# A change to a kernel

A Trainium2 kernel in raw Bass. Each change is traced through the code before it is run; then its result is given, and at the end why.

## The inputs

From the reference program:

~~~python
kernel_name = 'mk_hybrid_d1_jaxref_r4_18c4ee'
~~~

The reference program's inputs, by name, type and shape:

~~~text
L0_attn_a_x: float32 [16, 512, 256]
L0_attn_a_Wq: float32 [256, 256]
L0_attn_a_Wk: float32 [256, 256]
L0_attn_a_Wv: float32 [256, 256]
L0_attn_a_Wo: float32 [256, 256]
L0_attn_b_Wq: float32 [256, 256]
L0_attn_b_bq: float32 [256]
L0_attn_b_Wk: float32 [256, 256]
L0_attn_b_bk: float32 [256]
L0_attn_b_Wv: float32 [256, 256]
L0_attn_b_bv: float32 [256]
L0_attn_b_Wf: float32 [16, 256]
L0_attn_b_bf: float32 [16]
L0_attn_b_Wo: float32 [256, 256]
L0_attn_b_bo: float32 [256]
L0_ffn_router_w: float32 [64, 256]
L0_ffn_w_gate: float32 [64, 256, 192]
L0_ffn_w_up: float32 [64, 256, 192]
L0_ffn_w_down: float32 [64, 192, 256]
L0_ffn_ws_gate_up: float32 [256, 384]
L0_ffn_ws_down: float32 [192, 256]
~~~

## The kernel

This version passes the check below. Parts that the changes do not touch are left out, as marked.

~~~python
import numpy as np
def wait(eng, sem, value):
    if not isinstance(value, int) or value > 0:
        eng.wait_ge(sem, value)
def passed_by(eng, passed):
    eng.sem_inc(passed, 1)
def walk(eng, total, trip, look_back, stages):
    deepest = max(lag for lag, _ in stages)
    lead = trip * -(-(deepest + look_back) // trip)
    def step(s, k, peeled):
        for lag, stage in stages:
            if not peeled or 0 <= s - lag < total:
                stage(s - lag, (k - lag) % trip)
# ... lines 14 to 22 left out
def attention_project(nc, dram, x_in, wq, wk, wv, const, ahead):
# ... lines 24 to 28 left out
    P, D, H, DK = 128, 256, 16, 16
    TPB, TRIP = 4, 8
    S = TPB * P
    SEQS = 16
    TILES = SEQS * TPB
    HALF = DK // 2
    with ExitStack() as ctx:
        def sb(name, shape, dt=fp32):
            return ctx.enter_context(nc.sbuf_tensor("a1_" + name, shape, dt))
        def pb(name, shape, dt=fp32):
            return ctx.enter_context(nc.psum_tensor("a1_" + name, shape, dt))
        def sem(name):
            return nc.alloc_semaphore("a1_" + name)
# ... lines 42 to 44 left out
        ident = const["ident_sb"]
# ... lines 46 to 61 left out
        parts = sb("parts", [P, 2, 3, 4, S], bf16)
# ... lines 63 to 66 left out
        const_in, w_turned, w_copied, setup = sem("const_in"), sem("w_turned"), sem("w_copied"), sem("setup")
# ... lines 68 to 77 left out
        def _(sp):
# ... lines 79 to 87 left out
            def store_v(n, k):
                if k % TPB == TPB - 1:
                    sp.wait_ge(v_copied, n + 1)
                    first = (n - TPB + 1) * P
# ... lines 92 to 104 left out
        def _(pool):
# ... lines 106 to 114 left out
            def split(n, k):
                j, u = k % TPB, k % 2
                pool.wait_ge(mid_done, n + 1)
                nc.gpsimd.tensor_tensor(parts[:, k // TPB, 2, :, j * P:(j + 1) * P], rest[:, u, :].rearrange("p (g t) -> p g t", g=4), parts[:, k // TPB, 1, :, j * P:(j + 1) * P],
                                        ALU.subtract).then_inc(low_done, 1)
            def rotated(n, k):
# ... lines 121 to 123 left out
                nc.gpsimd.tensor_tensor(qk[:, u, :], rot_cos[:, u, :], rot_sin[:, u, :], ALU.add).then_inc(qk_done, 1)
            walk(pool, TILES, TRIP, TRIP, [(0, inverse_deviation), (4, rotated), (7, split)])
        @block.vector
        def _(dve):
            for i in range(6):
                dve.wait_ge(w_turned, i + 1)
                for c in range(2):
                    dst = w_qk[:, c, i * P:(i + 1) * P] if i < 4 else w_v[:, c, (i - 4) * P:(i - 3) * P]
                    last = nc.vector.tensor_copy(dst, ps_t[i % 2][:, c, :])
                last.then_inc(w_copied, 1)
# ... lines 134 to 141 left out
            def normalise(n, k):
# ... lines 143 to 145 left out
                nc.vector.tensor_scalar(xn[:, j, :], xt[:, k, :], mean_var[:, j, 0:1], rstd[:, j],
                                        ALU.subtract, ALU.mult).then_inc(xn_done, 1)
            def rotate(n, k):
# ... lines 149 to 153 left out
                heads = ps_qk[u][:].rearrange("p (h d) -> p h d", d=DK)
# ... lines 155 to 162 left out
            def remainder(n, k):
# ... lines 164 to 166 left out
                nc.vector.tensor_tensor(rest[:, u, :].rearrange("p (g t) -> p g t", g=4), ps_t[u][:], parts[:, k // TPB, 0, :, j * P:(j + 1) * P],
                                        ALU.subtract).then_inc(rest_done, 1)
            walk(dve, TILES, TRIP, TRIP, [(0, statistics), (4, rotate), (6, remainder), (1, normalise)])
        @block.scalar
        def _(act):
            for held, source in ahead:
                act.dma_start(held, source).then_inc(ahead_loaded, 16)
            def evacuate_x(n, k):
# ... lines 175 to 177 left out
                nc.scalar.activation(xnT[:, u], ps_x[:], ACT.Copy).then_inc(xnT_done, 1)
            def evacuate_v(n, k):
# ... lines 180 to 183 left out
                nc.scalar.activation(v[:, k // TPB, j, :], ps_v[u][:], ACT.Copy).then_inc(v_copied, 1)
            def high(n, k):
# ... lines 186 to 189 left out
                nc.scalar.activation(parts[:, k // TPB, 0, :, j * P:(j + 1) * P], ps_t[u][:], ACT.Copy).then_inc(high_done, 1)
            def middle(n, k):
                j, u = k % TPB, k % 2
                act.wait_ge(rest_done, n + 1)
                nc.scalar.activation(parts[:, k // TPB, 1, :, j * P:(j + 1) * P], rest[:, u, :].rearrange("p (g t) -> p g t", g=4), ACT.Copy).then_inc(mid_done, 1)
            walk(act, TILES, TRIP, TRIP, [(7, middle), (2, evacuate_x), (3, evacuate_v), (5, high)])
            act.wait_ge(ahead_loaded, 16 * len(ahead))
        @block.tensor
        def _(pe):
            pe.wait_ge(const_in, 16 * 6)
            for i in range(6):
                wait(pe, w_copied, i - 1)
                for c in range(2):
                    last = nc.tensor.transpose(ps_t[i % 2][:, c, :], w_rows[:, i, c * P:(c + 1) * P], ident[:])
                last.then_inc(w_turned, 1)
            pe.wait_ge(w_copied, 6)
            def turn_x(n, k):
# ... lines 207 to 209 left out
                for c in range(2):
                    last = nc.tensor.transpose(ps_x[:, c, :], xn[:, j, c * P:(c + 1) * P], ident[:])
                last.then_inc(x_turned, 1)
            def project(n, k):
# ... lines 214 to 218 left out
                last.then_inc(qk_projected, 1)
                wait(pe, v_copied, n - 1)
                for c in range(2):
                    last = nc.tensor.matmul(ps_v[u][:], xnT[:, u, c, :], w_v[:, c, :], start=c == 0, stop=c == 1)
                last.then_inc(v_projected, 1)
            def turn_qk(n, k):
                j, u = k % TPB, k % 2
                pe.wait_ge(qk_done, n + 1)
                wait(pe, rest_done, n - 1)
                for g in range(4):
                    last = nc.tensor.transpose(ps_t[u][:, g, :], qk[:, u, g * P:(g + 1) * P], ident[:])
                last.then_inc(qk_turned, 1)
            walk(pe, TILES, TRIP, TRIP, [(2, turn_x), (3, project), (5, turn_qk)])
def attention_mix(nc, dram, x_in, x_out, const):
    import concourse.bass as bass
    from concourse import mybir
    from contextlib import ExitStack
    fp32, bf16 = mybir.dt.float32, mybir.dt.bfloat16
# ... lines 237 to 252 stand in the diff
        def pb(name, shape, dt=fp32):
            return ctx.enter_context(nc.psum_tensor("a2_" + name, shape, dt))
        def sem(name):
            return nc.alloc_semaphore("a2_" + name)
        woT = sb("woT", [P, 2, D])
        ident, wo_rows = const["ident_sb"], const["wo_rows"]
        qs = [sb(f"qs{u}", [P, H, S], bf16) for u in range(2)]
        ks = [sb(f"ks{u}", [P, H, S], bf16) for u in range(2)]
# ... lines 261 to 383 stand in the diff
        def _(pe):
# ... lines 385 to 556 stand in the diff
    fp32, bf16 = mybir.dt.float32, mybir.dt.bfloat16
    ALU, ACT, AX = mybir.AluOpType, mybir.ActivationFunctionType, mybir.AxisListType
    P, D, T, E, SF, CAP = 128, 256, 8192, 64, 192, 128
    SR = SF - P
    TILES, TPR = T // P, 4
    ROUNDS, S = TILES // TPR, TPR * P
    XB, RB, HELD = 3, 4, 4
    XT = 10
    MARK = -1e30
    GROUP = 4
    GROUPS = E // GROUP
    slots, slots_f = const["slots"], const["slots_f"]
    L_NORM, L_LOGITS, L_GATE = 1, 2, 3
    EARLY = ROUNDS // 2
    COUNTED = ROUNDS + L_GATE
    ASSIGN = [COUNTED + k // 2 for k in range(GROUPS)]
    def shared_at(r):
        return 2 * r + 2 if r < EARLY else r + EARLY + 2
    STEPS = shared_at(ROUNDS - 1) + 3
    with ExitStack() as ctx:
        def sb(name, shape, dt=fp32):
            return ctx.enter_context(nc.sbuf_tensor(f"{tag}f_" + name, shape, dt))
        def pb(name, shape, dt=fp32):
            return ctx.enter_context(nc.psum_tensor(f"{tag}f_" + name, shape, dt))
        def sem(name):
            return nc.alloc_semaphore(f"{tag}f_" + name)
        w_gu, w_d = const["ws_gate_up_sb"], const["ws_down_sb"]
        ident, rw_rows, spare_row = const["ident_sb"], const["rw_rows"], const["spare_row_sb"]
# ... lines 585 to 598 left out
        row = sb("row", [P, RB, TPR, D + E])
        x_turned = sb("x_turned", [P, 2, XT * S])
# ... lines 601 to 605 left out
        total = sb("total", [P, 2, TPR, 1])
# ... lines 607 to 610 left out
        count = sb("count", [P, E])
        number = sb("number", [P, E])
        empty = sb("empty", [P, E])
        act_g = sb("act_g", [P, 2, 2, S])
        hT = sb("hT", [P, 2, 2, S])
        xr = sb("xr", [P, 2, TPR, D])
        xo = sb("xo", [P, 2, TPR, D])
        ps_x = pb("ps_x", [P, 2, 2 * P])
        ps_l = pb("ps_l", [P, TPR * P])
        ps_c = pb("ps_c", [P, TPR * P])
        ps_h = [pb(f"ps_h{i}", [P, S]) for i in range(3)]
        ps_d = [pb(f"ps_d{q}", [P, 2, D]) for q in range(2)]
        setup, w_turned, w_copied, pad_stored = (sem(n) for n in ("setup", "w_turned", "w_copied", "pad_stored"))
        x_loaded = [sem(f"x_loaded{k}") for k in range(XB)]
        xr_loaded = [sem(f"xr_loaded{k}") for k in range(2)]
        row_stored = [sem(f"row_stored{k}") for k in range(RB)]
        stored = [sem(f"stored{k}") for k in range(2)]
        (stats_done, mv_done, ve_done, rstd_done, xn_done, x_was_turned, x_kept, logits_ready, top8_done, logit_done, exp_done, chosen_done,
# ... lines 629 to 634 left out
        gated, silu_done, h_done, down_done, down_copied, added = (sem(n) for n in (
# ... lines 636 to 646 left out
        def _(sp):
# ... lines 648 to 650 left out
            def load_residual(r):
                wait(sp, stored[r % 2], 16 * (r // 2))
                sp.dma_start(xr[:, r % 2], rounds_of(x_in, r)).then_inc(xr_loaded[r % 2], 16)
            def store_rows(s):
                sp.wait_ge(gate_done, s + 1)
                sp.dma_start(rounds_of(dram["rows"], s), row[:, s % RB]).then_inc(row_stored[s % RB], 16)
            def store(r):
                sp.wait_ge(added, 2 * (r + 1))
                sp.dma_start(rounds_of(x_out, r), xo[:, r % 2]).then_inc(stored[r % 2], 16)
# ... lines 660 to 662 left out
            sp.dma_start(dram["rows"][T:T + P, :], zeros[:]).then_inc(pad_stored, 16)
# ... lines 664 to 676 left out
        def _(pool):
# ... lines 678 to 701 left out
            def add(r):
                pool.wait_ge(xr_loaded[r % 2], 16 * (r // 2 + 1))
                for q in range(2):
                    half = xo[:, r % 2, 2 * q:2 * q + 2, :]
# ... lines 706 to 709 left out
        def _(dve):
# ... lines 711 to 727 left out
            def normalise(s):
# ... lines 729 to 742 left out
            def shift(s):
# ... lines 744 to 764 left out
            def reach(k):
                dve.wait_ge(counted, 1)
                heads = slice(GROUP * k, GROUP * (k + 1))
# ... lines 768 to 792 left out
        def _(act):
            def keep(q):
                def stage(s):
                    act.wait_ge(x_was_turned, 2 * s + q + 1)
                    wait(act, gated, 3 * (s - XT + 1))
                    first = (TPR * (s % XT) + 2 * q) * P
                    nc.scalar.activation(x_turned[:, :, first:first + 2 * P], ps_x[:], ACT.Copy).then_inc(x_kept, 1)
# ... lines 800 to 830 left out
                def stage(s):
                    pe.wait_ge(xn_done, TPR * s + 2 * q + 2)
                    wait(pe, x_kept, 2 * s + q)
                    for t in range(2):
                        for c in range(2):
                            last = nc.tensor.transpose(ps_x[:, c, t * P:(t + 1) * P], row[:, s % RB, 2 * q + t, c * P:(c + 1) * P], ident[:])
                    last.then_inc(x_was_turned, 1)
# ... lines 838 to 914 left out
    P, D, T, E, F = 128, 256, 8192, 64, 192
    PAIRS, C = E // 2, 2
# ... lines 917 to 919 left out
    slots, slots_f = const["slots"], const["slots_f"]
    L_SAME, L_TURN, L_GU, L_TURN_H, L_DOWN, L_SCATTER = 2, 3, 4, 5, 6, 7
    with ExitStack() as ctx:
        def sb(name, shape, dt=fp32):
            return ctx.enter_context(nc.sbuf_tensor(f"{tag}e_" + name, shape, dt))
        def pb(name, shape, dt=fp32):
            return ctx.enter_context(nc.psum_tensor(f"{tag}e_" + name, shape, dt))
        def sem(name):
            return nc.alloc_semaphore(f"{tag}e_" + name)
        ident, spare_row = const["ident_sb"], const["spare_row_sb"]
# ... lines 930 to 1034 left out
                def stage(i):
                    act.wait_ge(h_ready, 2 * i + j + 1)
                    wait(act, h_done, 2 * (i - 2) + j + 1)
                    nc.scalar.activation(act_g[:, i % 2, j, :], ps_h[j][:, 0, :], ACT.Silu).then_inc(silu_done, 1)
# ... lines 1039 to 1064 left out
                def stage(i):
                    e = 2 * i + j
                    dve.wait_ge(silu_done, e + 1)
                    wait(dve, h_turned, i - 1)
                    nc.vector.scalar_tensor_tensor(h[:, i % 2, j, :], act_g[:, i % 2, j, :], xg[:, i % XB, j, D + e:D + e + 1], ps_h[j][:, 1, :],
                                                   ALU.mult, ALU.mult).then_inc(h_done, 1)
# ... lines 1071 to 1081 left out
    ALU, ACT, AX = mybir.AluOpType, mybir.ActivationFunctionType, mybir.AxisListType
    P, D, H, DK, B = 128, 256, 16, 16, 8
# ... lines 1084 to 1086 left out
    VW = 2 * DK
# ... lines 1088 to 1092 left out
    L_NORM, L_TURN, L_VF, L_LOGS, L_FEED, L_PHI, L_UPTO, L_EXPAND, L_S, L_PV, L_OUT, L_ADD = 1, 2, 3, 4, 6, 7, 8, 10, 11, 12, 13, 14
# ... lines 1094 to 1096 left out
        def sb(name, shape, dt=fp32):
            return ctx.enter_context(nc.sbuf_tensor("b_" + name, shape, dt))
        def pb(name, shape, dt=fp32):
            return ctx.enter_context(nc.psum_tensor("b_" + name, shape, dt))
        def sem(name):
            return nc.alloc_semaphore("b_" + name)
# ... lines 1103 to 1107 left out
        ident = const["ident_sb"]
# ... lines 1109 to 1144 left out
        spread = sb("spread", [P, 2, H, STEPS, COLS])
        weight = sb("weight", [P, 2, H, P])
        o_sb = sb("o_sb", [P, 2, 4 * P])
        den = sb("den", [P, 2, H])
        att = sb("att", [P, 2, D])
        attT = sb("attT", [P, 2, 2, P])
        xo = sb("xo", [P, B, D])
        ps_p = pb("ps_p", [P, SG * P])
        ps_a = pb("ps_a", [P, SG * P])
        ps_s = [pb(f"ps_s{u}", [P, HALVES, PAIR * P]) for u in range(ROWS)]
        ps_o = pb("ps_o", [P, 4, P])
        ps_w = pb("ps_w", [P, 4, P])
        setup, masks_done, w_turned, w_copied = (sem(n) for n in ("setup", "masks_done", "w_turned", "w_copied"))
        x_loaded = [sem(f"x_loaded{k}") for k in range(HOLD)]
        stored = [sem(f"stored{k}") for k in range(B)]
# ... lines 1160 to 1179 left out
            def store(n):
                sp.wait_ge(added, n + 1)
                sp.dma_start(group_rows(x_out, n), xo[:, n % B, :]).then_inc(stored[n % B], 16)
# ... lines 1183 to 1353 left out
            def copy_output(n):
                act.wait_ge(o_ready, n + 1)
                wait(act, o_turned, n - 1)
                nc.scalar.activation(o_sb[:, n % 2, :], ps_o[:].rearrange("p i a -> p (i a)"), ACT.Identity, bias=den_eps[:]).then_inc(o_copied, 1)
            def copy_att(n):
                act.wait_ge(att_turned, n + 1)
                wait(act, out_ready, n - 1)
                nc.scalar.activation(attT[:, n % 2], ps_w[:, 0:2, :], ACT.Copy).then_inc(attT_done, 1)
# ... lines 1362 to 1416 left out
            def mix_values(n):
                pe.wait_ge(weight_done, ROWS * (n + 1))
                wait(pe, o_copied, n)
                for i in range(4):
                    for j in range(4):
                        h = 4 * i + j
                        last = nc.tensor.matmul(ps_o[VW * j:VW * (j + 1), i, :], v_aug[:, n % VB, h, :], weight[:, n % 2, place(h), :], start=True, stop=True)
                last.then_inc(o_ready, 1)
# ... lines 1425 to 1430 left out
            def turn_att(n):
                pe.wait_ge(att_done, n + 1)
                for c in range(2):
                    last = nc.tensor.transpose(ps_w[:, c, :], att[:, n % 2, c * P:(c + 1) * P], ident[:])
                last.then_inc(att_turned, 1)
# ... lines 1436 to 1447 left out
    P, D, E, SF, STEPS = 128, 256, 64, 192, 16
    held, ahead = {}, []
# ... lines 1450 to 1474 left out
    for name, parts in (("b_vf", "vf"), ("b_o", "o")):
        tile, at = hold(name, [P, sum(a["L0_attn_b_b" + m].shape[0] for m in parts)]), 0
# ... lines 1477 to 1488 left out
    P, D, T, E, SEQS, S = 128, 256, 8192, 64, 16, 512
# ... lines 1490 to 1492 left out
    split = {"parts": scratch("parts", (SEQS, 12, P, S), bf16), "v": scratch("v", (T, D))}
# ... lines 1494 to 1506 left out
        held, ahead = held_constants(nc, ctx, a)
# ... lines 1508 to 1519 left out
    P, S, DK, T = 128, 512, 16, 8192
# ... lines 1521 to 1525 left out
    step, col = p // 8, p % 8
# ... lines 1527 to 1555 left out
~~~

## The check

Each version is built for the chip and then run in the instruction-level simulator with its race detector on. The run must end, and the outputs must be finite and agree with the reference within bounds. A version can fail by a data race, a semaphore race, a deadlock, NaN or inf, wrong values, a read of memory that it has not written, or a refusal by the build. The simulator fills memory that was never written with NaN and refuses most reads of bytes that still belong to an earlier tile.

## Change 1, to the kernel above

~~~diff
--- before.py
+++ after.py
@@ -237,16 +237,33 @@
     ALU, ACT, AX = mybir.AluOpType, mybir.ActivationFunctionType, mybir.AxisListType
     P, D, H, DK, S = 128, 256, 16, 16, 512
     SEQS, QT = 16, S // P
-    PERIOD = 2 * H
+    PAIRS = H // 2
+    PERIOD = 2 * PAIRS
+    TOTAL = SEQS * PAIRS
+    HALF = H // 2
+    VW = 2 * DK
     Q_PARTS = (0, 0, 1, 1, 0, 2)
     K_PARTS = (0, 1, 0, 1, 2, 0)
-    SLOTS = len(Q_PARTS)
-    K_MAX = SLOTS * DK
-    K_ALL = K_MAX + 2
-    HALF = H // 2
-    VW = 2 * DK
-    L_TURN, L_MSPLIT, L_S, L_PV, L_OCOPY, L_OTURN, L_ONORM = 1, 2, 12, 17, 18, 19, 20
-    L_ATT = L_ONORM + 1
+    MAX_SLOTS = 3
+    ROW = ((0, 16, 32, 48, 64, 80), (64, 80, 96, 0, 16, 32))
+    SHIFT_ROW = (96, 48)
+    K_ALL = (98, 112)
+    L_TURN, L_S, L_MIX, L_OCOPY, L_OTURN = 1, 6, 8, 9, 10
+    L_ATT, L_OUT, L_STORE = (10, 12), (11, 13), 14
+    def turns_in_order(order, total):
+        at, n = {}, 0
+        for s in range(total):
+            for name, lag, every, phase in order:
+                if 0 <= s - lag < TOTAL and (s - lag) % every == phase:
+                    at[name, s] = n
+                    n += 1
+        return at
+    M_RING, S_RING = 2, 3
+    M_ORDER = [("max0", 0, 1, 0), ("max1", 0, 1, 0), ("shift", L_TURN, 4, 3), ("output", L_OTURN, 2, 1), ("max2", 0, 1, 0), ("max3", 0, 1, 0),
+               ("out0", L_OUT[0], PAIRS, PAIRS - 1), ("out1", L_OUT[1], PAIRS, PAIRS - 1)]
+    S_ORDER = [(f"score{i}", L_S, 1, 0) for i in range(8)] + [(f"att{q}", L_ATT[q], PAIRS, PAIRS - 1) for q in range(2)]
+    M_AT, S_AT = turns_in_order(M_ORDER, TOTAL + 16), turns_in_order(S_ORDER, TOTAL + 16)
+    M_PERIOD, S_PERIOD = 2 * (4 * PAIRS + 2 + PAIRS // 2 + 2), 2 * (8 * PAIRS + 2)
     with ExitStack() as ctx:
         def sb(name, shape, dt=fp32):
             return ctx.enter_context(nc.sbuf_tensor("a2_" + name, shape, dt))
@@ -261,123 +278,168 @@
         vs = sb("vs", [P, QT, D])
         va = [sb(f"va{u}", [P, QT, H * VW]) for u in range(2)]
         xr = [sb(f"xr{u}", [P, QT, D]) for u in range(2)]
-        row_max = sb("row_max", [P, 2, QT, H])
-        m_parts = sb("m_parts", [HALF, 2, 2, S], bf16)
+        row_max = sb("row_max", [P, 2, QT, 2, 4])
+        high = sb("high", [P, QT, 2, 4], bf16)
+        high_low = sb("high_low", [P, QT, 2, 2, 4])
+        m_parts = sb("m_parts", [2 * HALF, 2, S], bf16)
         probs = sb("probs", [P, 2, 4, QT, S])
         o_sb = sb("o_sb", [P, 2, S])
         rden = sb("rden", [P, 2, QT, 4])
         att = sb("att", [P, 2, QT, D])
         attT = sb("attT", [P, 2, 4, P])
         xo = sb("xo", [P, 2, 2, D])
-        ps_m = [pb(f"ps_m{u}", [P, S]) for u in range(2)]
-        ps_s = [pb(f"ps_s{u}", [P, 2, S]) for u in range(2)]
+        ps_m = [pb(f"ps_m{u}", [P, 2, S]) for u in range(M_RING)]
+        ps_s = [pb(f"ps_s{u}", [P, S]) for u in range(S_RING)]
         ps_o = pb("ps_o", [P, S])
-        ps_w = pb("ps_w", [P, 4, P])
-        w_turned, w_copied, ones_set = sem("w_turned"), sem("w_copied"), sem("ones_set")
+        w_turned, w_copied = sem("w_turned"), sem("w_copied")
+        rows_set = [sem(f"rows_set{u}") for u in range(2)]
         va_zeroed, va_ones = sem("va_zeroed"), sem("va_ones")
-        qk_loaded = [[sem(f"qk_loaded{u}{f}") for f in range(2)] for u in range(2)]
+        first_loaded = [[sem(f"first_loaded{u}{f}") for f in range(2)] for u in range(2)]
+        rest_loaded = [[sem(f"rest_loaded{u}{f}") for f in range(2)] for u in range(2)]
         v_loaded, va_done, pool_passed = sem("v_loaded"), sem("va_done"), sem("pool_passed")
         xr_loaded = [sem(f"xr_loaded{u}") for u in range(2)]
         m_loaded = [sem(f"m_loaded{f}") for f in range(2)]
-        max_ready, max_done, m_turned, m_high, m_low = (sem(n) for n in ("max_ready", "max_done", "m_turned", "m_high", "m_low"))
-        s_ready, exp_done, pv_done, o_copied, o_turned, rden_done, o_normed = (sem(n) for n in (
-            "s_ready", "exp_done", "pv_done", "o_copied", "o_turned", "rden_done", "o_normed"))
-        att_turned, attT_done, projected, added = (sem(n) for n in ("att_turned", "attT_done", "projected", "added"))
+        m_filled, m_drained, s_filled, s_drained = sem("m_filled"), sem("m_drained"), sem("s_filled"), sem("s_drained")
+        high_set, high_wide, low_set = sem("high_set"), sem("high_wide"), sem("low_set")
+        pv_done, o_copied, rden_done = sem("pv_done"), sem("o_copied"), sem("rden_done")
         stored = [sem(f"stored{q}") for q in range(2)]
         block = ctx.enter_context(nc.Block())
-        class Head:
+        class Pair:
             def __init__(self, base, k):
                 self.base, self.k = base, k
-                self.h, self.u = k % H, k // H % 2
-            def count(self, per_period, extra):
-                return self.base * per_period + extra
-        def uses(step, first, period=PERIOD):
-            n = -((first - step.k) // period)
-            n = step.base * (PERIOD // period) + n
-            return min(max(0, n), SEQS * H // period) if isinstance(n, int) else n
-        def walk_heads(eng, stages):
+                self.p, self.u = k % PAIRS, k // PAIRS % 2
+            def count(self, per_pair, extra):
+                return self.base * PERIOD * per_pair + self.k * per_pair + extra
+            def ahead(self, pairs):
+                return Pair(self.base, self.k + pairs)
+        def turn_of(table, per_period, name, step):
+            if isinstance(step.base, int):
+                return table.get((name, PERIOD * step.base + step.k), -1)
+            first = table[name, PERIOD + step.k]
+            assert table[name, TOTAL - 2 * PERIOD + step.k] - first == (TOTAL // PERIOD - 3) * per_period
+            return step.base * per_period + (first - per_period)
+        def m_turn(name, step):
+            return turn_of(M_AT, M_PERIOD, name, step)
+        def s_turn(name, step):
+            return turn_of(S_AT, S_PERIOD, name, step)
+        def m_bank(name, step):
+            s = step.k if not isinstance(step.base, int) else PERIOD * step.base + step.k
+            return ps_m[M_AT[name, s if isinstance(step.base, int) else PERIOD + s] % M_RING]
+        def s_bank(name, step):
+            s = step.k if not isinstance(step.base, int) else PERIOD * step.base + step.k
+            return ps_s[S_AT[name, s if isinstance(step.base, int) else PERIOD + s] % S_RING]
+        def walk_pairs(eng, stages):
             deepest = max(lag for lag, _ in stages)
-            total = SEQS * H
             def step(base, k, peeled):
                 for lag, stage in stages:
-                    if peeled and not 0 <= PERIOD * base + k - lag < total:
+                    if peeled and not 0 <= PERIOD * base + k - lag < TOTAL:
                         continue
-                    stage(Head(base, k - lag), Head(base, k))
+                    stage(Pair(base, k - lag), Pair(base, k))
             for k in range(PERIOD):
                 step(0, k, True)
-            with eng.Fori(1, SEQS // 2) as base:
+            with eng.Fori(1, TOTAL // PERIOD) as base:
                 for k in range(PERIOD):
                     step(base, k, False)
             for k in range(deepest):
-                step(SEQS // 2, k, True)
-        A_TURN = (H - 1 + L_ATT, H - 1 + L_ATT + 8)
-        A_PROJ = (H - 1 + L_ATT + 1, H - 1 + L_ATT + 9)
-        def ps_w_free(pe, step):
-            wait(pe, m_low, uses(step, HALF - 1 + L_TURN, HALF))
-            wait(pe, o_normed, uses(step, 3 + L_OTURN, 4))
-            wait(pe, attT_done, uses(step, A_TURN[0], H) + uses(step, A_TURN[1], H))
-            wait(pe, added, uses(step, A_PROJ[0], H) + uses(step, A_PROJ[1], H))
+                step(TOTAL // PERIOD, k, True)
         @block.sync
         def _(sp):
-            def load_qk(b, u, f):
-                wait(sp, s_ready, 2 * (H * (b - 2) + HALF * (f + 1)))
-                heads = slice(f * HALF, (f + 1) * HALF)
+            def load_qk(b, u, f, slots, loaded):
                 for tiles, parts_of, half in ((qs, Q_PARTS, 0), (ks, K_PARTS, 2)):
-                    for slot, part in enumerate(parts_of):
-                        src = dram["parts"][b, 4 * part + half + f].rearrange("(h d) t -> d h t", d=DK)
-                        sp.dma_start(tiles[u][slot * DK:(slot + 1) * DK, heads, :], src).then_inc(qk_loaded[u][f], 16)
-            def load_m(b, u, f):
-                wait(sp, m_low, 2 * b + f + 1)
-                wait(sp, m_high, 2 * b + f + 1)
-                heads = slice(f * HALF, (f + 1) * HALF)
-                for part in range(2):
-                    sp.dma_start(qs[u][K_MAX + part:K_MAX + part + 1, heads, :], m_parts[:, f, part, :]).then_inc(m_loaded[f], 16)
-            def sequence(b, u, last):
-                load_m(b, u, 0)
+                    for slot in slots:
+                        src = dram["parts"][b, 4 * parts_of[slot] + half + f].rearrange("(g e d) t -> e d g t", e=2, d=DK)
+                        for e in range(2):
+                            row = ROW[e][slot]
+                            sp.dma_start(tiles[u][row:row + DK, f * HALF + e:(f + 1) * HALF:2, :], src[e]).then_inc(loaded[u][f], 16)
+            def scores_read(seq, f):
+                wait(sp, s_filled, s_turn("score7", seq.ahead(4 * f + 3 + L_S)) + 1)
+            def load_m(seq, u, f):
+                wait(sp, m_drained, m_turn("shift", seq.ahead(4 * f + 3 + L_TURN)) + 1)
+                for e in range(2):
+                    for r in range(2):
+                        row, at = SHIFT_ROW[e] + r, e * HALF + r * 4
+                        sp.dma_start(qs[u][row:row + 1, f * HALF + e:(f + 1) * HALF:2, :], m_parts[at:at + 4, f, :]).then_inc(m_loaded[f], 16)
+            def sequence(seq, b, u, last):
+                before = seq.ahead(-PAIRS)
+                if not last:
+                    scores_read(before, 0)
+                    load_qk(b + 1, 1 - u, 0, range(MAX_SLOTS), first_loaded)
+                    if isinstance(b, int) and b == 0:
+                        sp.wait_ge(rows_set[1], 3)
+                    load_qk(b + 1, 1 - u, 0, range(MAX_SLOTS, len(Q_PARTS)), rest_loaded)
+                load_m(seq, u, 0)
                 wait(sp, va_done, b)
                 sp.dma_start(vs[:], x_rows(dram["v"], b)).then_inc(v_loaded, 16)
                 if not last:
-                    for f in range(2):
-                        load_qk(b + 1, 1 - u, f)
-                load_m(b, u, 1)
-                wait(sp, added, 2 * (b - 1))
+                    scores_read(before, 1)
+                    load_qk(b + 1, 1 - u, 1, range(MAX_SLOTS), first_loaded)
+                    load_qk(b + 1, 1 - u, 1, range(MAX_SLOTS, len(Q_PARTS)), rest_loaded)
+                load_m(seq, u, 1)
+                wait(sp, m_drained, m_turn("out1", before.ahead(-1 + L_OUT[1])) + 1)
                 sp.dma_start(xr[u][:], x_rows(x_in, b)).then_inc(xr_loaded[u], 16)
             def x_rows(t, b):
                 return t[bass.ds(b * S, S), :].rearrange("(t p) d -> p t d", p=P)
             for f in range(2):
-                load_qk(0, 0, f)
-            sequence(0, 0, False)
-            sequence(1, 1, False)
-            with sp.Fori(1, SEQS // 2 - 1) as i:
+                load_qk(0, 0, f, range(MAX_SLOTS), first_loaded)
+            sp.wait_ge(rows_set[0], 3)
+            for f in range(2):
+                load_qk(0, 0, f, range(MAX_SLOTS, len(Q_PARTS)), rest_loaded)
+            for b in range(4):
+                sequence(Pair(b // 2, b % 2 * PAIRS), b, b % 2, False)
+            with sp.Fori(2, SEQS // 2 - 1) as i:
                 for u in range(2):
-                    sequence(2 * i + u, u, False)
-            sequence(SEQS - 2, 0, False)
-            sequence(SEQS - 1, 1, True)
+                    sequence(Pair(i, u * PAIRS), 2 * i + u, u, False)
+            for b in (SEQS - 2, SEQS - 1):
+                sequence(Pair(b // 2, b % 2 * PAIRS), b, b % 2, b == SEQS - 1)
         @block.gpsimd
         def _(pool):
             def heads_of(u):
                 return va[u][:].rearrange("p t (h w) -> p t h w", w=VW)
             for u in range(2):
-                nc.gpsimd.memset(ks[u][K_MAX:K_ALL, :, :], 1.0).then_inc(ones_set, 1)
-            pool.wait_ge(ones_set, 2)
+                nc.gpsimd.memset(ks[u][32:64, 1::2, :], -1.0).then_inc(rows_set[u], 1)
+                nc.gpsimd.memset(qs[u][32:64, 1::2, :], 0.0).then_inc(rows_set[u], 1)
+                nc.gpsimd.memset(ks[u][96:98, 0::2, :], -1.0).then_inc(rows_set[u], 1)
+                pool.wait_ge(rows_set[u], 3)
             for u in range(2):
                 nc.gpsimd.memset(va[u][:], 0.0).then_inc(va_zeroed, 1)
             pool.wait_ge(va_zeroed, 2)
             for u in range(2):
                 nc.gpsimd.memset(heads_of(u)[:, :, :, DK:DK + 1], 1.0).then_inc(va_ones, 1)
             pool.wait_ge(va_ones, 2)
-            def spread(b, u):
-                pool.wait_ge(v_loaded, 16 * (b + 1))
-                wait(pool, pv_done, H * (b - 1))
+            def split(n, step):
+                if n.k % 4 != 3:
+                    return
+                group = n.k // 4
+                pool.wait_ge(m_drained, m_turn("max3", n) + 1)
+                passed_by(pool, pool_passed)
+                nc.gpsimd.tensor_copy(high[:], row_max[:, group % 2]).then_inc(high_set, 1)
+                pool.wait_ge(high_set, quarter(n))
+                passed_by(pool, pool_passed)
+                nc.gpsimd.tensor_copy(high_low[:, :, :, 0, :], high[:]).then_inc(high_wide, 1)
+                pool.wait_ge(high_wide, quarter(n))
+                nc.gpsimd.tensor_tensor(high_low[:, :, :, 1, :], row_max[:, group % 2], high_low[:, :, :, 0, :], ALU.subtract).then_inc(low_set, 1)
+            def spread(n, step):
+                if n.p != 0:
+                    return
+                pool.wait_ge(v_loaded, eighth(n, 16))
+                wait(pool, pv_done, n.count(2, -2 * PAIRS))
                 passed_by(pool, pool_passed)
                 for t in range(QT):
-                    last = nc.gpsimd.tensor_copy(heads_of(u)[:, t, :, 0:DK], vs[:, t, :].rearrange("p (h d) -> p h d", d=DK))
+                    last = nc.gpsimd.tensor_copy(heads_of(n.u)[:, t, :, 0:DK], vs[:, t, :].rearrange("p (h d) -> p h d", d=DK))
                 last.then_inc(va_done, 1)
-            def store(b, u):
-                for q in range(2):
-                    pool.wait_ge(added, 2 * b + q + 1)
-                    pool.dma_start(x_out[bass.ds(b * S + q * 2 * P, 2 * P), :].rearrange("(t p) d -> p t d", p=P), xo[:, q]).then_inc(stored[q], 16)
-            walk(pool, SEQS, 2, 2, [(0, spread), (2, store)])
+            def quarter(n):
+                return n.base * (PERIOD // 4) + n.k // 4 + 1
+            def eighth(n, per):
+                return n.base * (PERIOD // PAIRS * per) + (n.k // PAIRS + 1) * per
+            def store(q):
+                def stage(n, step):
+                    if n.p != PAIRS - 1:
+                        return
+                    pool.wait_ge(m_drained, m_turn(f"out{q}", n.ahead(L_OUT[q])) + 1)
+                    row = n.base * (2 * S) + (n.k // PAIRS) * S + q * 2 * P
+                    pool.dma_start(x_out[bass.ds(row, 2 * P), :].rearrange("(t p) d -> p t d", p=P), xo[:, q]).then_inc(stored[q], 16)
+                return stage
+            walk_pairs(pool, [(L_TURN, split), (L_S, spread), (L_OUT[0] + 1, store(0)), (L_OUT[1] + 1, store(1))])
             for q in range(2):
                 pool.wait_ge(stored[q], 16 * SEQS)
         @block.tensor
@@ -385,172 +447,172 @@
             for i in range(2):
                 wait(pe, w_copied, i)
                 for c in range(2):
-                    last = nc.tensor.transpose(ps_w[:, c, :], wo_rows[:, i, c * P:(c + 1) * P], ident[:])
+                    last = nc.tensor.transpose(ps_m[0][:, 0, c * P:(c + 1) * P], wo_rows[:, i, c * P:(c + 1) * P], ident[:])
                 last.then_inc(w_turned, 1)
             pe.wait_ge(w_copied, 2)
             def max_products(t):
                 def stage(n, step):
-                    u, h = n.u, n.h
-                    if h % HALF == 0 and t == 0:
-                        pe.wait_ge(qk_loaded[u][h // HALF], 16 * 2 * SLOTS * (n.base + 1))
-                    wait(pe, max_done, n.count(QT * PERIOD, QT * n.k + t - 1))
-                    nc.tensor.matmul(ps_m[t % 2][:], qs[u][0:K_MAX, h, t * P:(t + 1) * P], ks[u][0:K_MAX, h, :],
-                                     start=True, stop=True).then_inc(max_ready, 1)
-                return stage
-            def turn_max(n, step):
-                if n.h % HALF != HALF - 1:
+                    u = n.u
+                    if n.p % 4 == 0 and t == 0:
+                        pe.wait_ge(first_loaded[u][n.p // 4], 16 * 4 * MAX_SLOTS * (n.base + 1))
+                    name = f"max{t}"
+                    wait(pe, m_drained, m_turn(name, step) + 1 - M_RING)
+                    for e in range(2):
+                        rows = slice(ROW[e][0], ROW[e][0] + MAX_SLOTS * DK)
+                        last = nc.tensor.matmul(m_bank(name, step)[:, e, :], qs[u][rows, 2 * n.p + e, t * P:(t + 1) * P], ks[u][rows, 2 * n.p + e, :],
+                                                start=True, stop=True)
+                    last.then_inc(m_filled, 1)
+                return stage
+            def turn_shift(n, step):
+                if n.p % 4 != 3:
                     return
-                pe.wait_ge(max_done, n.count(QT * PERIOD, QT * (n.k + 1)))
-                ps_w_free(pe, step)
-                h0 = n.h - HALF + 1
+                pe.wait_ge(low_set, n.base * (PERIOD // 4) + n.k // 4 + 1)
+                wait(pe, m_drained, m_turn("shift", step) + 1 - M_RING)
+                bank = m_bank("shift", step)
                 for t in range(QT):
-                    last = nc.tensor.transpose(ps_w[0:HALF, t, :], row_max[:, n.u, t, h0:h0 + HALF], ident[:])
-                last.then_inc(m_turned, 1)
-            def scores(half):
+                    last = nc.tensor.transpose(bank[0:2 * HALF, 0, t * P:(t + 1) * P], high_low[:, t].rearrange("p e r g -> p (e r g)"), ident[:])
+                last.then_inc(m_filled, 1)
+            def scores(i):
                 def stage(n, step):
-                    u, h = n.u, n.h
-                    if isinstance(n.base, int) and n.base == 0 and n.k == 0:
-                        pe.wait_ge(ones_set, 2)
-                    if h % HALF == 0 and half == 0:
-                        pe.wait_ge(m_loaded[h // HALF], n.count(64, 32 * (n.k // H + 1)))
-                    wait(pe, exp_done, n.count(2 * PERIOD, 2 * n.k + half - 1))
-                    for i in range(2):
-                        t = 2 * half + i
-                        last = nc.tensor.matmul(ps_s[half][:, i, :], ks[u][0:K_ALL, h, t * P:(t + 1) * P], qs[u][0:K_ALL, h, :],
-                                                start=True, stop=True)
-                    last.then_inc(s_ready, 1)
-                return stage
-            def mix_values(first):
+                    u, e, t = n.u, i // QT, i % QT
+                    if n.p % 4 == 0 and i == 0:
+                        f = n.p // 4
+                        pe.wait_ge(rest_loaded[u][f], 16 * 4 * (len(Q_PARTS) - MAX_SLOTS) * (n.base + 1))
+                        pe.wait_ge(rows_set[u], 3)
+                        pe.wait_ge(m_loaded[f], n.base * 128 + n.k // PAIRS * 64 + 64)
+                    name = f"score{i}"
+                    wait(pe, s_drained, s_turn(name, step) + 1 - S_RING)
+                    h = 2 * n.p + e
+                    nc.tensor.matmul(s_bank(name, step)[:], ks[u][0:K_ALL[e], h, t * P:(t + 1) * P], qs[u][0:K_ALL[e], h, :],
+                                     start=True, stop=True).then_inc(s_filled, 1)
+                return stage
+            def mix_values(second):
                 def stage(n, step):
-                    if (n.h % 4 == 0) != first:
-                        return
-                    t = n.h % 4
-                    group = n.k // 4
+                    t = 2 * (n.k % 2) + second
+                    group = n.k // 2
                     if t == 0:
-                        pe.wait_ge(exp_done, n.count(2 * PERIOD, 2 * n.k + 8))
-                        wait(pe, o_copied, n.count(PERIOD // 4, group))
-                        if n.h == 0:
-                            pe.wait_ge(va_done, n.count(2, n.k // H + 1))
+                        pe.wait_ge(s_drained, s_turn("score7", n.ahead(1 + L_S)) + 1)
+                        wait(pe, o_copied, n.base * (PERIOD // 2) + group)
+                        if n.p == 0:
+                            pe.wait_ge(va_done, n.base * 2 + n.k // PAIRS + 1)
+                    h0 = 4 * (n.p // 2)
                     for j in range(4):
-                        h = n.h - t + j
-                        last = nc.tensor.matmul(ps_o[VW * j:VW * (j + 1), :], va[n.u][:, t, h * VW:(h + 1) * VW],
+                        last = nc.tensor.matmul(ps_o[VW * j:VW * (j + 1), :], va[n.u][:, t, (h0 + j) * VW:(h0 + j + 1) * VW],
                                                 probs[:, group % 2, j, t, :], start=t == 0, stop=t == QT - 1)
                     last.then_inc(pv_done, 1)
                 return stage
             def turn_output(n, step):
-                if n.h % 4 != 3:
+                if n.p % 2 != 1:
                     return
-                group = n.k // 4
-                pe.wait_ge(o_copied, n.count(PERIOD // 4, group + 1))
-                ps_w_free(pe, step)
+                group = n.k // 2
+                pe.wait_ge(o_copied, n.base * (PERIOD // 2) + group + 1)
+                wait(pe, m_drained, m_turn("output", step) + 1 - M_RING)
+                bank = m_bank("output", step)
                 for t in range(QT):
-                    last = nc.tensor.transpose(ps_w[:, t, :], o_sb[:, group % 2, t * P:(t + 1) * P], ident[:])
-                last.then_inc(o_turned, 1)
+                    last = nc.tensor.transpose(bank[:, 0, t * P:(t + 1) * P], o_sb[:, group % 2, t * P:(t + 1) * P], ident[:])
+                last.then_inc(m_filled, 1)
             def turn_att(q):
                 def stage(n, step):
-                    if n.h != H - 1:
+                    if n.p != PAIRS - 1:
                         return
-                    pe.wait_ge(o_normed, n.count(PERIOD // 4, n.k // 4 + 1))
-                    ps_w_free(pe, step)
+                    pe.wait_ge(m_drained, m_turn("output", n.ahead(L_OTURN)) + 1)
+                    wait(pe, s_drained, s_turn(f"att{q}", step) + 1 - S_RING)
+                    bank = s_bank(f"att{q}", step)
                     for t in range(2):
                         for c in range(2):
-                            last = nc.tensor.transpose(ps_w[:, 2 * t + c, :], att[:, n.u, 2 * q + t, c * P:(c + 1) * P], ident[:])
-                    last.then_inc(att_turned, 1)
+                            at = (2 * t + c) * P
+                            last = nc.tensor.transpose(bank[:, at:at + P], att[:, n.u, 2 * q + t, c * P:(c + 1) * P], ident[:])
+                    last.then_inc(s_filled, 1)
                 return stage
             def project(q):
                 def stage(n, step):
-                    if n.h != H - 1:
+                    if n.p != PAIRS - 1:
                         return
-                    pe.wait_ge(attT_done, n.count(4, 2 * (n.k // H) + q + 1))
-                    ps_w_free(pe, step)
-                    out = ps_w[:].rearrange("p a b -> p (a b)")
+                    pe.wait_ge(s_drained, s_turn(f"att{q}", n.ahead(L_ATT[q])) + 1)
+                    wait(pe, m_drained, m_turn(f"out{q}", step) + 1 - M_RING)
+                    bank = m_bank(f"out{q}", step)
                     for t in range(2):
                         for c in range(2):
-                            last = nc.tensor.matmul(out[:, t * D:(t + 1) * D], attT[:, q, 2 * t + c, :], woT[:, c, :], start=c == 0, stop=c == 1)
-                    last.then_inc(projected, 1)
-                return stage
-            walk_heads(pe, [(0, max_products(0)), (L_S, scores(0)), (0, max_products(1)), (L_PV, mix_values(False)), (0, max_products(2)),
-                      (L_S, scores(1)), (0, max_products(3)), (L_PV, mix_values(True)), (L_TURN, turn_max), (L_OTURN, turn_output),
-                      (A_TURN[0] - H + 1, turn_att(0)), (A_PROJ[0] - H + 1, project(0)),
-                      (A_TURN[1] - H + 1, turn_att(1)), (A_PROJ[1] - H + 1, project(1))])
+                            last = nc.tensor.matmul(bank[:, 0, t * D:(t + 1) * D], attT[:, q, 2 * t + c, :], woT[:, c, :], start=c == 0, stop=c == 1)
+                    last.then_inc(m_filled, 1)
+                return stage
+            walk_pairs(pe, [(0, max_products(0)), (L_S, scores(0)), (L_S, scores(1)), (L_MIX + 1, mix_values(1)),
+                            (0, max_products(1)), (L_S, scores(2)), (L_S, scores(3)), (L_TURN, turn_shift), (L_OTURN, turn_output),
+                            (0, max_products(2)), (L_S, scores(4)), (L_S, scores(5)), (L_MIX, mix_values(0)),
+                            (0, max_products(3)), (L_S, scores(6)), (L_S, scores(7)),
+                            (L_ATT[0], turn_att(0)), (L_ATT[1], turn_att(1)), (L_OUT[0], project(0)), (L_OUT[1], project(1))])
         @block.vector
         def _(dve):
             for i in range(2):
                 dve.wait_ge(w_turned, i + 1)
                 for c in range(2):
-                    last = nc.vector.tensor_copy(woT[:, c, i * P:(i + 1) * P], ps_w[:, c, :])
+                    last = nc.vector.tensor_copy(woT[:, c, i * P:(i + 1) * P], ps_m[0][:, 0, c * P:(c + 1) * P])
                 last.then_inc(w_copied, 1)
-            def maxima(half):
+            def maxima(t):
                 def stage(n, step):
-                    for t in (2 * half, 2 * half + 1):
-                        dve.wait_ge(max_ready, n.count(QT * PERIOD, QT * n.k + t + 1))
-                        nc.vector.tensor_reduce(row_max[:, n.u, t, n.h:n.h + 1], ps_m[t % 2][:], AX.X, ALU.max).then_inc(max_done, 1)
-                return stage
-            def low_max(n, step):
-                if n.h % HALF != HALF - 1:
+                    name = f"max{t}"
+                    dve.wait_ge(m_filled, m_turn(name, step) + 1)
+                    nc.vector.tensor_reduce(row_max[:, n.k // 4 % 2, t, :, n.p % 4], m_bank(name, step)[:], AX.X, ALU.max).then_inc(m_drained, 1)
+                return stage
+            def copy_shift(n, step):
+                if n.p % 4 != 3:
                     return
-                f = n.h // HALF
-                dve.wait_ge(m_high, n.count(4, n.k // HALF + 1))
-                nc.vector.scalar_tensor_tensor(m_parts[:, f, 1, :], ps_w[0:HALF].rearrange("p a b -> p (a b)"), -1.0, m_parts[:, f, 0, :],
-                                               ALU.mult, ALU.subtract).then_inc(m_low, 1)
+                f = n.p // 4
+                dve.wait_ge(m_filled, m_turn("shift", step) + 1)
+                wait(dve, m_loaded[f], n.base * 128 + n.k // PAIRS * 64)
+                nc.vector.tensor_copy(m_parts[:, f, :], m_bank("shift", step)[0:2 * HALF, 0, :]).then_inc(m_drained, 1)
             def normalise(n, step):
-                if n.h % 4 != 3:
+                if n.p % 2 != 1:
                     return
-                group = n.k // 4
-                dve.wait_ge(o_turned, n.count(PERIOD // 4, group + 1))
-                heads = ps_w[:].rearrange("p t (j w) -> p t j w", w=VW)
+                group = n.k // 2
+                dve.wait_ge(m_filled, m_turn("output", step) + 1)
+                heads = m_bank("output", step)[:, 0, :].rearrange("p (t j w) -> p t j w", t=QT, w=VW)
                 nc.vector.reciprocal(rden[:, group % 2], heads[:, :, :, DK]).then_inc(rden_done, 1)
-                dve.wait_ge(rden_done, n.count(PERIOD // 4, group + 1))
-                h0 = n.h - 3
+                dve.wait_ge(rden_done, n.base * (PERIOD // 2) + group + 1)
+                h0 = 4 * (n.p // 2)
                 dst = att[:, n.u, :, h0 * DK:(h0 + 4) * DK].rearrange("p t (j d) -> p t j d", d=DK)
                 over = rden[:, group % 2].rearrange("p t (j o) -> p t j o", o=1).to_broadcast([P, QT, 4, DK])
-                nc.vector.tensor_tensor(dst, heads[:, :, :, 0:DK], over, ALU.mult).then_inc(o_normed, 1)
+                nc.vector.tensor_tensor(dst, heads[:, :, :, 0:DK], over, ALU.mult).then_inc(m_drained, 1)
             def residual(q):
                 def stage(n, step):
-                    if n.h != H - 1:
+                    if n.p != PAIRS - 1:
                         return
-                    dve.wait_ge(projected, n.count(4, 2 * (n.k // H) + q + 1))
+                    dve.wait_ge(m_filled, m_turn(f"out{q}", step) + 1)
                     if q == 0:
-                        dve.wait_ge(xr_loaded[n.u], n.count(16, 16 * (n.k // PERIOD + 1)))
-                    wait(dve, stored[q], n.count(32, 16 * (n.k // H)))
-                    out = ps_w[:].rearrange("p a b -> p (a b)").rearrange("p (t d) -> p t d", d=D)
-                    nc.vector.tensor_tensor(xo[:, q], out, xr[n.u][:, 2 * q:2 * q + 2, :], ALU.add).then_inc(added, 1)
-                return stage
-            walk_heads(dve, [(0, maxima(0)), (L_MSPLIT, low_max), (A_PROJ[0] - H + 2, residual(0)), (A_PROJ[1] - H + 2, residual(1)),
-                       (L_ONORM, normalise), (0, maxima(1))])
+                        dve.wait_ge(xr_loaded[n.u], n.base * 16 + n.k // PERIOD * 16 + 16)
+                    wait(dve, stored[q], n.base * 32 + n.k // PAIRS * 16)
+                    out = m_bank(f"out{q}", step)[:, 0, :].rearrange("p (t d) -> p t d", d=D)
+                    nc.vector.tensor_tensor(xo[:, q], out, xr[n.u][:, 2 * q:2 * q + 2, :], ALU.add).then_inc(m_drained, 1)
+                return stage
+            walk_pairs(dve, [(0, maxima(0)), (0, maxima(1)), (L_TURN, copy_shift), (L_OTURN, normalise), (0, maxima(2)), (0, maxima(3)),
+                             (L_OUT[0], residual(0)), (L_OUT[1], residual(1))])
         @block.scalar
         def _(act):
-            def high_max(n, step):
-                if n.h % HALF != HALF - 1:
+            def exponentials(i):
+                def stage(n, step):
+                    group, j, t = n.k // 2, 2 * (n.k % 2) + i // QT, i % QT
+                    if j == 0:
+                        wait(act, pv_done, n.count(2, t + 1 - 2 * QT))
+                    name = f"score{i}"
+                    act.wait_ge(s_filled, s_turn(name, step) + 1)
+                    nc.scalar.activation(probs[:, group % 2, j, t, :], s_bank(name, step)[:], ACT.Exp, scale=DK ** -0.5).then_inc(s_drained, 1)
+                return stage
+            def copy_output(n, step):
+                if n.p % 2 != 1:
                     return
-                f = n.h // HALF
-                act.wait_ge(m_turned, n.count(4, n.k // HALF + 1))
-                wait(act, m_loaded[f], n.count(64, 32 * (n.k // H)))
-                nc.scalar.activation(m_parts[:, f, 0, :], ps_w[0:HALF].rearrange("p a b -> p (a b)"), ACT.Copy, scale=-1.0).then_inc(m_high, 1)
-            def exponentials(n, step):
-                group = n.k // 4
-                if n.h % 4 == 0:
-                    wait(act, pv_done, n.count(PERIOD, n.k - 4))
-                for half in range(2):
-                    act.wait_ge(s_ready, n.count(2 * PERIOD, 2 * n.k + half + 1))
-                    nc.scalar.activation(probs[:, group % 2, n.h % 4, 2 * half:2 * half + 2, :], ps_s[half][:], ACT.Exp,
-                                         scale=DK ** -0.5).then_inc(exp_done, 1)
-            def copy_output(n, step):
-                if n.h % 4 != 3:
-                    return
-                group = n.k // 4
-                act.wait_ge(pv_done, n.count(PERIOD, n.k + 1))
-                wait(act, o_turned, n.count(PERIOD // 4, group - 1))
+                group = n.k // 2
+                act.wait_ge(pv_done, n.count(2, 2))
+                wait(act, m_filled, m_turn("output", n.ahead(L_OTURN - 4)) + 1)
                 nc.scalar.activation(o_sb[:, group % 2, :], ps_o[:], ACT.Copy).then_inc(o_copied, 1)
             def copy_att(q):
                 def stage(n, step):
-                    if n.h != H - 1:
+                    if n.p != PAIRS - 1:
                         return
-                    act.wait_ge(att_turned, n.count(4, 2 * (n.k // H) + q + 1))
-                    nc.scalar.activation(attT[:, q], ps_w[:], ACT.Copy).then_inc(attT_done, 1)
-                return stage
-            walk_heads(act, [(L_MSPLIT, high_max), (A_TURN[0] - H + 2, copy_att(0)), (A_TURN[1] - H + 2, copy_att(1)), (L_OCOPY, copy_output),
-                       (L_S, exponentials)])
+                    act.wait_ge(s_filled, s_turn(f"att{q}", step) + 1)
+                    nc.scalar.activation(attT[:, q], s_bank(f"att{q}", step)[:].rearrange("p (a b) -> p a b", b=P), ACT.Copy).then_inc(s_drained, 1)
+                return stage
+            walk_pairs(act, [(L_S, exponentials(0)), (L_S, exponentials(1)), (L_OCOPY, copy_output)]
+                       + [(L_S, exponentials(i)) for i in range(2, 8)] + [(L_ATT[0], copy_att(0)), (L_ATT[1], copy_att(1))])
 def moe_front(nc, tag, dram, x_in, x_out, const):
     from concourse import mybir
     from contextlib import ExitStack
~~~

### Trace

1. Hunks in order.
 - Constants: heads become pairs, `TOTAL` 128, `PERIOD` 16, row maps `ROW`, `SHIFT_ROW`, `K_ALL`, and build-time turn tables `M_AT`, `S_AT`.
 - Tiles: `row_max`, `m_parts` reshaped, `high`, `high_low` added; `ps_m` two tiles of [P,2,S], `ps_s` three of [P,S], `ps_w` gone. New semaphores `m_filled/m_drained/s_filled/s_drained`, `first_loaded/rest_loaded`, `rows_set`.
 - Sync: loads by slot and parity, new `sequence`. Pool: new memsets, `split`, `spread`, `store`.
 - Tensor, vector and scalar stages move to pair granularity and turn counts.

2. PSUM space. `ps_m` is 4 KiB per tile, two banks each, four banks. `ps_s` takes three, `ps_o` one: eight of eight. SBUF shrinks: `row_max` 512 to 256 B, `m_parts` 4096 to 2048 B, against 64 B and 256 B added.

3. Are all operand rows of the score product written? Even heads read rows 0:98. `ROW[0]` fills 0..95, `SHIFT_ROW` 96 and 97 come from `load_m`, and `ks` 96:98 is -1. Odd heads read 0:112. Slots 0..2 sit at 64..111, slots 3..5 at 0..47, shift rows are 48 and 49, and rows 50..63 are `qs` 0 times `ks` -1. Nothing is unwritten. The max product reads rows 0..47 or 64..111, exactly the first three slots. Its two row tiles write banks `[:, 0]` and `[:, 1]`, so different row tiles do not share a bank.

4. Does a memset race a load? The odd-head memset covers 32:64 and slot 5 lands at 32..47. `sp.wait_ge(rows_set[0], 3)` precedes the rest loads of buffer 0; `sp.wait_ge(rows_set[1], 3)` those of buffer 1. First loads touch odd heads only at 64..111 and even heads at 0..47, so they share no bytes with the memsets, though partitions interleave by head. The `qs` shift row 48 is also written after `rows_set`.

5. Signs and layout. `high_low[:, t]` flattens to e*8 + r*4 + g. `load_m` takes `at = e * HALF + r * 4`, four partitions, to heads f*8+e step 2, which is 2g+e. The row holds +max, the key row -1, so the score is s - high - low. The maximum uses only three of six products. It is a common shift per query, which the denominator cancels.

6. Do the turn tables agree with issue order? M order is max0, max1, shift, output, max2, max3, out0, out1. PE's list without scores gives max0, max1, turn_shift, turn_output, max2, max3, project0, project1. DVE gives the same. S order is score0..7, att0, att1; PE and ACT match. Lags 1, 10, 11/13 and 6, 10/12 match too.

7. Periods. Per 16 steps: 64 max, 4 shift, 8 output, 4 out = 80 = `M_PERIOD`, even. S: 128 + 4 = 132 = `S_PERIOD`, divisible by 3. Is the table affine wherever the loop looks? The last missing warm-up entries would be out0 at step 10 and out1 at step 12. The earliest loop lookup is `copy_output` at base 1, k 0: n.k = -9, ahead 6, step 13, key present since output runs at odd steps from 11. Affine holds from 13 on.

8. First, middle, last trips. PE step 0: max0 turn 0 waits for no `m_drained`, max2 turn 2 waits `m_drained` ≥ 1. At step 4: max0, max1, then shift after 18 earlier turns, turn 18, bank 0, waits 17. The loop runs base 1..7, steps 16..127. Tail: PE deepest 13 ends at 140, where out1 of n=127 falls; ACT ends at 139, pool at 141; the table reaches 143.

9. Is `row_max` reused too early? Group g+2 overwrites group g. Its maxima wait `m_filled`, whose matmul follows `turn_shift(g)` on PE, which waited `low_set`. Pool had finished reading. `high_low` is single: `split(g+1)` waits max3 of that group drained, again behind PE's transpose of group g. The Pool chain itself waits `high_set` and `high_wide`.

10. `m_parts` and `m_loaded`. Four DMAs add 64. `copy_shift` waits `n.base * 128 + n.k // PAIRS * 64`, the full earlier count, before overwriting; SP issues the next four only after that drain. So PE's wait for +64 cannot be met by later increments. Sequence 3, base 1, k 8: 192 before, 256 needed, correct.

11. Load counts: 2 tiles × 3 slots × 2 parities = 12 DMAs, 192, equal to `16 * 4 * MAX_SLOTS`. Reuse of the buffer waits score7 of pair 8(b-1)+4f+3, step 8b+1 or 8b+5. Maxima of that half are older on PE, and both semaphores were already waited in full. The shift row in the same buffer is covered by the same earlier wait.

12. Can SP block its consumers? Sequence b waits steps 8b+1, 8b+4 (shift 0), 8b+5, 8b+8 (shift 1), and xr at 8b+4. PE needs m half 0 at 8b+6, m half 1 at 8b+10, next first loads at 8b+8 and 8b+12. Each need lies after the waits before its DMA. V: `spread` at 8b+6 needs the v load, issued after 8b+4; PE uses it at 8b+8. b=15 waits shift at step 128, which exists.

13. `probs`: pair n, chunk t waits 2n+t-7, the fourth being the mix at PE step n+6 placed before score2. ACT cannot stall PE: score0 and score1 precede it with three banks, and exponentials 0..3 wait only on that mix or older ones. `copy_output` at n+9 waits `pv_done` 2n+2, given by mix_values(1) early in that step; mix_values(0) of the next group waits `o_copied` only after score5. Score5 waits exp2, which follows that copy. No cycle. PV order by t is 0,1,2,3 because lag 9 precedes lag 8 in a step.

14. Output tail. `o_sb` reuse waits output at step n+6, group g-2. `turn_att` waits normalise of its own pair. `attT[:, q]` is rewritten after an `att` fill later on PE than its projection. The xr reload waits out1 at step 8b+4, which is sequence b-2; b=0 and b=1 give turn -1 and skip rightly. `xo` waits `stored` 16b; the row for b=15 is 8192-512. `ps_m[0]` in setup is freed by `w_copied` 2.

15. Legality. The new memsets start at 32 and 96, matmul inputs at 0 or 64, GpSimd touches only SBUF, DVE takes one PSUM tensor per instruction, and the writes to PSUM come from PE. The reduce takes [P,2,S] to [P,2].

16. Weighing: no fault stands. The riskiest new access is the drain-counted reuse of the shared `ps_m` ring, closed by `wait(pe, m_drained, m_turn(name, step) + 1 - M_RING)` with matching orders on PE and DVE. Remaining doubt is the head-interleaved memset beside first loads, disjoint by bytes. The forecast is a pass.

Verdict before the run: it passes the check (chance of passing: 84 in 100).

### Result

The version deadlocked.

~~~text
DeadlockException: Deadlock detected!
simulate(): machine quiescent with 7 timeline(s) still parked — deadlock:
  Core 0: SP waits for DVE, DVE waits for PE, PE waits for SP.
  The program has branches, so an instruction said to be still to come may never run.
  Core 0: SP is stuck at I-1977 (DMACopy, kernel.py:361): a2_m_drained (Sem122) is 81 and must be >= 93. DVE I-4817 (TensorReduce, kernel.py:555) adds 1 on each pass of its loop, and DVE is stuck in that loop at I-4870; 89 more instructions would add to it.
  Core 0: DVE is stuck at I-4870 (TensorReduce, kernel.py:555): a2_m_filled (Sem121) is 81 and must be >= 82. PE I-3209 (Matmult, kernel.py:462) adds 1 on each pass of its loop, and PE is stuck in that loop at I-3368; 89 more instructions would add to it.
  Core 0: PE is stuck at I-3368 (EventSemaphore, just before kernel.py:486): a2_rest_loaded11 (Sem113) is 192 and must be >= 384. SP I-1996 (DMACopy, kernel.py:353) would add 16, but comes 17 instructions after I-1977, where SP is stuck; 35 more instructions would add to it.
  Core 0: ACT is stuck at I-5512 (Activation, kernel.py:598): a2_s_filled (Sem123) is 97 and must be >= 98. PE I-3215 (Matmult, kernel.py:486) adds 1 on each pass of its loop, and PE is stuck in that loop at I-3368; 183 more instructions would add to it.
  Core 0: PL is stuck at I-25955 (FusedRegOps, just before kernel.py:440): a2_m_drained (Sem122) is 81 and must be >= 85. DVE I-4817 (TensorReduce, kernel.py:555) adds 1 on each pass of its loop, and DVE is stuck in that loop at I-4870; 89 more instructions would add to it.
~~~

## Trying a fix

PE is parked before line 486, `score0`, with `rest_loaded11` at 192 and 384 required. `m_filled` at 81 and `s_filled` at 97 place it at step 18, the loop's base 1, k 2. With `L_S` = 6 the stage gets `Pair(1, -4)`, pair 12 of sequence 1, half 1. Its rest loads are the first 12 DMAs on that semaphore, 192. The added line multiplies by `n.base + 1` and so asks for 384, sequence 3's loads. SP issues those only after the shift drain of step 20, `m_drained` 93, behind PE. A repair must count the pair's own period: add `n.k // PERIOD`, as `xr_loaded` does. `first_loaded` keeps its form because its lag is 0; the other lagged counts already carry `n.k`.

~~~diff
--- before.py
+++ after.py
@@ -478,5 +478,6 @@
                     if n.p % 4 == 0 and i == 0:
                         f = n.p // 4
-                        pe.wait_ge(rest_loaded[u][f], 16 * 4 * (len(Q_PARTS) - MAX_SLOTS) * (n.base + 1))
+                        loads = 16 * 4 * (len(Q_PARTS) - MAX_SLOTS)
+                        pe.wait_ge(rest_loaded[u][f], n.base * loads + n.k // PERIOD * loads + loads)
                         pe.wait_ge(rows_set[u], 3)
                         pe.wait_ge(m_loaded[f], n.base * 128 + n.k // PAIRS * 64 + 64)
~~~

For `Pair(1, -4)` the wait becomes 192 - 192 + 192 = 192, already reached; `Pair(1, 0)` still asks for 384, and the tail's `Pair(8, -4)` asks for 1536, the eight loads that exist. Each buffer is reloaded only after its old scores, so the count stays exact. No space or order changes. What remains is a second fault hidden beyond step 18, such as a race in the shared rings or a value error; the recounted turns and lags show none. Chance of passing: 85 in 100.

The patched version passed the check.

The run ends with correct outputs, so the check bears out the new target; a chip run was not made. The patch cures the fault: each score half now waits for exactly the rest loads of its own sequence and buffer. No order is added, and the early loading of the first three slots and the one-sequence load-ahead both stay. No other printed line needs the same mending.

## Why change 1 failed

A count taken from the loop's base must also carry the borrow of a lagged pair index, or it asks for a later use of the buffer. That rule is arithmetic in the code. Before the change the `qk_loaded` wait covered all six slots and stood in `max_products`, at lag 0, where `n.base + 1` is exact.

A chip would hang too: the Trainium skill's page on debugging hangs names unsatisfiable semaphore waits as a cause.

The trace in hindsight. Step 11 went wrong. It checked the count per use, 192 against `16 * 4 * MAX_SLOTS`, for the first loads only. It did not evaluate `(len(Q_PARTS) - MAX_SLOTS) * (n.base + 1)` at a lagged `n.k`. In `max_products` the same factor is right, because lag 0 keeps `n.k` in 0 to 15; at lag 6 it is not.

Step 12 took PE's needs as the steps where the data is used, without the values the waits demand, and it listed no need of the rest loads. Its claim that each need lies after the waits before its DMA is false: at step 18 PE asked for loads that SP issues only after the shift drain of step 20. Step 16's "no fault stands" falls with it. Step 8 evaluated turns at steps 0 and 4 and the ends of the tail, but no load wait in the loop's first trip. Step 10 tried `n.k` 8 for `m_loaded` and passed over -4.

The printed neighbour `n.base * 128 + n.k // PAIRS * 64 + 64` gives 128 at base 1, `n.k` -4, two uses of 64, so it carries the borrow. The `rest_loaded` line beside it had no such term until the patched version. With step 12's own order of SP waits, evaluating that line would have shown the cycle.

To carry over. When a software-pipelined loop passes a stage a lagged, possibly negative index, evaluate every semaphore target of that stage in the first loop trip at that negative index. A count of the form `n.base + 1` holds only where every index at which the wait is issued stays in 0 to `PERIOD` - 1, as it does at lag 0.
